# A change to a kernel

A Trainium2 kernel in Tile. Each change is traced through the code before it is run; then its result is given, and at the end why.

## The inputs

From the reference program:

~~~python
kernel_name = 'mk_adj_resnorm_d2_adj_512_70ba11'
def setup_inputs(seed: int = 0):
    np.random.seed(seed)
    _w = jnp.asarray
    def _rec_inputs():
        import jax
        import jax.numpy as jnp
        _gk = jax.random.key(seed)
        x = -0.0005207 + 1.001 * jax.random.normal(jax.random.fold_in(_gk, 1), (64, 256, 512), jnp.float32)
        _a = jax.random.bernoulli(jax.random.fold_in(_gk, 2), 0.0625, (64, 256, 256))
        _a = jnp.logical_or(_a, jnp.eye(256, dtype=bool))
        _af = _a.astype(jnp.float32)
        adj = _af
        _nm = jnp.ones((64, 256), dtype=bool)
        nodemask = _nm
        return x, adj, nodemask
    x, adj, nodemask = _rec_inputs()
    def _L0_gnn_setup():
        import jax, jax.numpy as jnp
        import numpy as np
        N = 4096
        F_IN = 512
        UNITS = 64
        HEADS = 8
        NEG_BIG = -10000000000.0
        key = jax.random.key(seed)
        ks = jax.random.split(key, 7)
        X = jax.random.normal(ks[0], (1, N, F_IN), dtype=jnp.float32)
        A = (jax.random.uniform(ks[1], (1, N, N)) < 0.008).astype(jnp.float32)
        A = jnp.maximum(A, jnp.eye(N, dtype=jnp.float32)[None])
        glorot = lambda k, shp: jax.random.uniform(k, shp, jnp.float32, -1.0, 1.0) * jnp.sqrt(6.0 / (shp[-2] + shp[-1]))
        W = glorot(ks[2], (HEADS, F_IN, UNITS))
        b = jnp.zeros((HEADS, UNITS), dtype=jnp.float32)
        a_self = glorot(ks[3], (HEADS, UNITS, 1))[..., 0]
        a_neigh = glorot(ks[4], (HEADS, UNITS, 1))[..., 0]
        return {'X': X, 'A': A, 'W': W, 'b': b, 'a_self': a_self, 'a_neigh': a_neigh}
    _L0_gnn_all = _L0_gnn_setup()
    _L0_gnn_in = {k: v for k, v in _L0_gnn_all.items() if k in ('W', 'b', 'a_self', 'a_neigh', )}
    del _L0_gnn_all
    def _L1_gnn_setup():
        import jax, jax.numpy as jnp
        import numpy as np
        HEADS = 8
        DIM_HEAD = 64
        LA = 0.33
        LD = 0.33
        LG = 0.33
        key = jax.random.key(seed)
        ks = jax.random.split(key, 6)
        B, N, D = (4, 1024, 512)
        inner = HEADS * DIM_HEAD
        x = jax.random.normal(ks[0], (B, N, D), jnp.float32)
        mask = jax.random.uniform(ks[1], (B, N)) < 0.9
        adjacency_mat = (jax.random.uniform(ks[2], (B, N, N)) < 0.05).astype(jnp.float32)
        distance_mat = jax.random.uniform(ks[3], (B, N, N), jnp.float32) * 5.0
        W_qkv = jax.random.normal(ks[4], (D, inner * 3), jnp.float32) * 0.02
        W_out = jax.random.normal(ks[5], (inner, D), jnp.float32) * 0.02
        b_out = jnp.zeros((D,), jnp.float32)
        return {'x': x, 'mask': mask, 'adjacency_mat': adjacency_mat, 'distance_mat': distance_mat, 'W_qkv': W_qkv, 'W_out': W_out, 'b_out': b_out}
    _L1_gnn_all = _L1_gnn_setup()
    _L1_gnn_in = {k: v for k, v in _L1_gnn_all.items() if k in ('W_qkv', 'W_out', 'b_out', )}
    del _L1_gnn_all
    return {
        "x": x,
        "adj": adj,
        "nodemask": nodemask,
        "L0_gnn_W": _L0_gnn_in["W"],
        "L0_gnn_b": _L0_gnn_in["b"],
        "L0_gnn_a_self": _L0_gnn_in["a_self"],
        "L0_gnn_a_neigh": _L0_gnn_in["a_neigh"],
        "L1_gnn_W_qkv": _L1_gnn_in["W_qkv"],
        "L1_gnn_W_out": _L1_gnn_in["W_out"],
        "L1_gnn_b_out": _L1_gnn_in["b_out"],
    }
~~~

## The kernel

This version passes the check below. Parts that the changes do not touch are left out, as marked.

~~~python
from contextlib import ExitStack
import concourse.bass as bass
import concourse.tile as tile
from concourse import mybir
from concourse.masks import make_identity
from concourse._compat import with_exitstack
FT = mybir.dt.float32
BF = mybir.dt.bfloat16
U8 = mybir.dt.uint8
AF = mybir.ActivationFunctionType
ALU = mybir.AluOpType
AX = mybir.AxisListType
@with_exitstack
def kernel_body(
    ctx: ExitStack,
    tc: tile.TileContext,
    x: bass.AP,
    adj: bass.AP,
    nodemask: bass.AP,
    w0: bass.AP,
    b0: bass.AP,
    a_self: bass.AP,
# ... lines 23 to 27 left out
):
    nc = tc.nc
    P = 128
    NB, N, F = x.shape
    H, _, U = w0.shape
    T = N // P
    C = F // P
    HG = H // 2
    UA = U + 1
    UX = U + 2
    NEG = 1e10
    HIDE = 2.0**100
    TINY = 1e-30
    LA = 0.33
    L_BOTH = 0.33
    EPS = 1e-5
    consts = ctx.enter_context(tc.tile_pool(name="consts", bufs=1))
    io = ctx.enter_context(tc.tile_pool(name="io", bufs=3))
    work = ctx.enter_context(tc.tile_pool(name="work", bufs=2))
    small = ctx.enter_context(tc.tile_pool(name="small", bufs=4))
    dram = ctx.enter_context(
        tc.tile_pool(name="dram", bufs=3, space=bass.MemoryType.DRAM)
    )
    psum = ctx.enter_context(
        tc.tile_pool(name="psum", bufs=2, space=bass.MemoryType.PSUM)
    )
    def ps_tile(shape, name):
        return psum.tile(shape, FT, tag="mm", name=name, bufs=4)
    matmul = nc.tensor.matmul
    def transpose(dst, src):
        nc.tensor.transpose(dst, src, ident[: src.shape[0], : src.shape[0]])
    traced, last = set(), {}
    def in_order():
        new = []
        for ins in reversed(nc.cur_bb.bb.instructions):
            if ins.name in traced:
                break
            traced.add(ins.name)
            new.append(ins)
        for ins in reversed(new):
            if ins.engine in last:
                tc.add_manual_dep(
                    ins,
                    last[ins.engine],
                    mybir.DependencyInfo(
                        mybir.DependencyClass.NoSync, mybir.DependencyReason.DATA
                    ),
                    reason="order of the source",
                )
            last[ins.engine] = ins.name
    X, XB, ADJB, MROW = {}, {}, {}, {}
    B = 32
    Q = P // B
    def load_blocks(dst, src):
        for q in range(Q):
            nc.sync.dma_start(
                dst[q * B : (q + 1) * B],
                src.rearrange("(k r) (c q s) -> q r c k s", r=B, q=Q, s=B)[q],
            )
    def transpose_blocks(dst, src):
        nc.vector.transpose(
            dst.rearrange("p c n -> p (c n)"), src.rearrange("p c k s -> p (c k s)")
        )
    def load(b):
        XB[b] = io.tile([P, C, N // B, B], FT, tag="xb", name=f"xb_{b}", bufs=1)
        load_blocks(XB[b], x[b])
    def load_adj(b):
        ADJB[b] = io.tile([P, T, N // B, B], FT, tag="adj", name=f"adj_{b}", bufs=1)
        load_blocks(ADJB[b], adj[b])
        MROW[b] = io.tile([P, N], U8, tag="mask", name=f"mask_{b}", bufs=4)
        nc.sync.dma_start(MROW[b], nodemask[b].partition_broadcast(P))
    def load_rows(b):
        X[b] = io.tile([P, T, F], FT, tag="x", name=f"x_{b}", bufs=1)
        nc.sync.dma_start(X[b], x[b].rearrange("(t p) f -> p t f", p=P))
    mask_sb = io.tile([NB, N], U8, tag="mask", name="mask_sb", bufs=4)
    nc.sync.dma_start(mask_sb, nodemask)
    X[0] = io.tile([P, T, F], FT, tag="x", name="x_0", bufs=1)
# ... lines 105 to 107 left out
    wf_sb = consts.tile([P, 7, C2, HG, UX], FT, name="wf_sb")
    wf12 = work.tile([P, C2, HG, UX], FT, tag="p", name="wf12", bufs=4)
    wf = [[wf_sb[:, 0], wf12], [wf_sb[:, 1], wf_sb[:, 2]]]
    def load_wf(engine, g):
        for c in range(C):
            engine.dma_start(
                wf[c // C2][g][:, c % C2, :, :U],
                w0[g * HG : (g + 1) * HG, c * P : (c + 1) * P, :].rearrange("h p u -> p h u"),
            )
    load_wf(nc.scalar, 0)
    a_bc = io.tile([P, 2, H, U], FT, tag="x1", name="a_bc", bufs=3)
# ... lines 119 to 124 left out
    acol = small.tile([P, 2, HG], FT, tag="acol", name="acol", bufs=1)
    for k, a in enumerate((a_self, a_neigh)):
        nc.sync.dma_start(acol[:, k, :], a.rearrange("(g r) u -> (r u) g", r=2))
    a2 = consts.tile([P, HG, 2, 2], FT, name="a2")
    nc.vector.memset(a2, 0.0)
    b0_bc = consts.tile([P, H, UX], FT, name="b0_bc")
# ... lines 131 to 135 left out
    wqk_sb = consts.tile([P, 7, C2, F], FT, name="wqk_sb")
    wv_sb = consts.tile([P, 7, C2, F2], FT, name="wv_sb")
    bo_bc = consts.tile([P, F], FT, name="bo_bc")
    wo_sb = consts.tile([P, C, F], FT, name="wo_sb")
    ident = consts.tile([P, P], FT, name="ident")
    make_identity(nc, ident)
    sel = work.tile([H, H + 1, P], FT, tag="rb", name="sel", bufs=1)
# ... lines 143 to 146 left out
    eps = consts.tile([P, 1], FT, name="eps")
    nc.vector.memset(eps, EPS)
    neg = consts.tile([P, 1], FT, name="neg")
    nc.vector.memset(neg, -NEG)
    ones = consts.tile([P, P // 4], FT, name="ones")
    nc.vector.memset(ones, 1.0 / LA)
    mhalf = consts.tile([P, T], FT, name="mhalf")
    nc.vector.memset(mhalf, -0.5)
    maskf = work.tile([NB, N], FT, tag="adjT", name="maskf", bufs=1)
    nc.vector.tensor_copy(maskf, mask_sb)
    pm = ps_tile([P, T, NB], "pm")
    for t in range(T):
        transpose(pm[:, t, :], maskf[:, t * P : (t + 1) * P])
    hide = consts.tile([P, T, NB], FT, name="hide")
    nc.vector.tensor_scalar(hide, pm, -1.0, HIDE, op0=ALU.add, op1=ALU.mult)
    m33 = consts.tile([P, T, NB], FT, name="m33")
    nc.vector.tensor_scalar_mul(m33, pm, L_BOTH)
    maskz = io.tile([NB, N], FT, tag="hb", name="maskz", bufs=1)
    nc.vector.transpose(maskz, maskf)
    def right_factors(w, w12):
        w11, w21, w22, m1, m2, m3, m4 = (w[:, i] for i in range(7))
        nc.vector.tensor_add(m3, w22, w12)
        nc.vector.tensor_sub(m2, m3, w11)
        nc.vector.tensor_sub(m1, w11, w12)
        nc.vector.tensor_sub(m4, w21, m2)
    rowmask = consts.tile([P, NB // B, N // B, B], FT, name="rowmask")
    def load_rowmask():
        for g in range(NB // B):
            for k in range(Q):
                nc.sync.dma_start(
                    rowmask[k * B : (k + 1) * B, g].rearrange("p i b -> p (i b)"),
                    maskz[g * B : (g + 1) * B, :],
                )
    def load_weights1():
        wk1 = work.tile([P, C2, F], FT, tag="p", name="wk1", bufs=4)
        wv12 = work.tile([P, C2, F2], FT, tag="both", name="wv12", bufs=4)
        parts = w_qkv.rearrange("(k c p) (h s u) -> s k c p h u", k=2, p=P, s=3, u=U)
        def get(dst, s, k, heads=slice(0, H)):
            for c in range(C2):
                nc.sync.dma_start(
                    dst[:, c].rearrange("p (h u) -> p h u", u=U), parts[s, k, c][:, heads]
                )
# ... lines 189 to 196 left out
        def combine(part):
            q1, q2, s1, s2, s3, s4, k2 = (wqk_sb[:, i] for i in range(7))
            if part == 0:
                nc.vector.tensor_add(s1, wk1, k2)
                nc.vector.tensor_sub(s2, s1, q1)
            elif part == 1:
                nc.vector.tensor_sub(s3, q1, wk1)
            elif part == 2:
                nc.vector.tensor_sub(s4, q2, s2)
            else:
                right_factors(wv_sb, wv12)
            in_order()
# ... lines 209 to 211 left out
    def left_factors(sums, hT):
        t1, t2, t3, t4 = (sums[:, i] for i in range(4))
        nc.vector.tensor_sub(t1, hT[:, k1, n2], hT[:, k1, n1])
        nc.vector.tensor_sub(t2, hT[:, k2, n2], t1)
        nc.vector.tensor_sub(t3, hT[:, k2, n2], hT[:, k1, n2])
        nc.vector.tensor_sub(t4, hT[:, k2, n1], t2)
    BANK = dict(p1="chain", p6="chain", p7="chain", p4="chain", p2="alone", p5="pair", p3="pair")
    FIRST = ("p1", "p2", "p5")
    COPIES = dict(p1=11, p6=12, p7=22, p4=21)
    ADDED = {11: "alone", 22: "pair", 12: "pair"}
    def seven(name, shape, matmuls, out):
        banks = {}
        def product(p):
            if p in FIRST:
                banks[BANK[p]] = ps_tile(shape, f"{name}_{p}")
            dst = banks[BANK[p]]
            todo = matmuls(p, dst)
# ... lines 229 to 239 left out
        def add(i):
            nc.vector.tensor_add(out[i], banks[ADDED[i]], out[i])
        return product, add
    def seven_rows(name, hT, sums, w, shape, out):
        left = dict(
            p1=hT[:, k1, n1],
            p2=hT[:, k2, n1],
            p6=sums[:, 1],
            p5=sums[:, 2],
            p7=sums[:, 0],
            p3=sums[:, 3],
            p4=hT[:, k2, n2],
        )
        right = dict(p1=0, p2=1, p6=4, p5=3, p7=5, p3=2, p4=6)
        return seven(
            name,
            shape,
            lambda p, d: [(d, left[p][:, c], w[:, right[p], c]) for c in range(C2)],
            out,
        )
    class LayerNorm:
        def __init__(self, src, b, what):
            self.src = src
            self.sums, self.nmean, self.rstd, self.shift = (
                small.tile([P, T], FT, tag=name, name=f"{name}_{what}_{b}")
                for name in ("sums", "nmean", "rstd", "shift")
            )
        def mean(self, ts=slice(0, T)):
            nc.gpsimd.tensor_scalar_mul(self.nmean[:, ts], self.sums[:, ts], -1.0 / F)
        def squares(self, ts=slice(0, T)):
            for t in range(ts.start, ts.stop):
                junk = small.tile([P, F], BF, tag="junk", name="junk", bufs=1)
                nc.scalar.activation(
                    junk,
                    self.src[:, t, :],
                    AF.Square,
                    bias=self.nmean[:, t : t + 1],
                    accum_out=self.rstd[:, t : t + 1],
                )
            rstd = self.rstd[:, ts]
            nc.gpsimd.tensor_scalar(
                rstd, rstd, 1.0 / F, EPS, op0=ALU.mult, op1=ALU.add
            )
            nc.gpsimd.tensor_tensor(rstd, rstd, mhalf[:, ts], op=ALU.pow)
            nc.gpsimd.tensor_mul(self.shift[:, ts], self.nmean[:, ts], rstd)
        def apply(self, ts=slice(0, T)):
            for t in range(ts.start, ts.stop):
                nc.scalar.activation(
                    self.src[:, t, :],
                    self.src[:, t, :],
                    AF.Identity,
                    bias=self.shift[:, t : t + 1],
                    scale=self.rstd[:, t : t + 1],
                )
    V0, GB, CCOL, AT, CT = {}, {}, {}, {}, {}
    WA = {}
    def attention_vectors(g, step):
        if step == 0:
            pw = ps_tile([P, C, P], f"pw_{g}")
            for c in range(C):
                for r in range(2):
                    matmul(
                        pw[r * U : (r + 1) * U, c, :],
                        wf[c // C2][g // 2][:, c % C2, 2 * (g % 2) + r, :U],
                        ident,
                        start=True,
                        stop=True,
                    )
            wT = WA[g] = work.tile([P, C, P], FT, tag="both", name=f"wT_{g}", bufs=4)
            nc.scalar.copy(wT, pw)
        if step == 1:
            if g == 0:
                for r in range(2):
                    rows = slice(r * U, (r + 1) * U)
                    nc.vector.tensor_copy(
                        a2[rows, :, r, :].rearrange("p g s -> p s g"), acol[rows]
                    )
            if g < 2:
                pwa = psum.tile([P, C, 4], FT, tag="sc", name=f"pwa_{g}", bufs=2)
            else:
                pwa = ps_tile([P, C, 4], f"pwa_{g}")
            WA[g, "logits"] = pwa
            for c in range(C):
                matmul(pwa[:, c, :], WA[g][:, c, :], a2[:, g], start=True, stop=True)
        if step == 2:
            pwa = WA[g, "logits"]
            for k in range(2):
                nc.vector.tensor_copy(
                    wf[k][g // 2][:, :, 2 * (g % 2) : 2 * (g % 2) + 2, U:],
                    pwa[:, k * C2 : (k + 1) * C2, :].rearrange("p c (r s) -> p c r s", r=2),
                )
        in_order()
    XT, XC = {}, {}
    def turned(b):
        def transposes():
            XT[b] = work.tile([P, C, N], FT, tag="xT", name=f"xT_{b}")
            transpose_blocks(XT[b], XB[b])
        def sums():
            XC[b] = work.tile([P, 4, C2, P], FT, tag="xC", name=f"xC_{b}", bufs=1)
            left_factors(XC[b], XT[b])
        return dict(xT=transposes, xC=sums)
    def proj0(b):
        if b == 0:
            XT[b] = work.tile([P, C, N], FT, tag="xT", name=f"xT_{b}")
        xT, xC = XT[b], XC.get(b)
        V0[b] = work.tile([P, T, H, UX], FT, tag="v0", name=f"v0_{b}", bufs=1)
        if b > 1:
            gb = work.tile([P, H, N + 1], FT, tag="gb", name=f"gb_{b}", bufs=1)
            GB[b] = [gb[:, h, :N] for h in range(H)]
        CCOL[b] = small.tile([P, T, H], FT, tag="ccol", name=f"ccol_{b}", bufs=2)
        pa = work.tile([P, T, N], FT, tag="adjT", name=f"adjT_{b}", bufs=1)
        FAR = {}
        def far():
            AT[b] = work.tile([P, T, N], FT, tag="at", name=f"at_{b}", bufs=1)
            FAR[0] = work.tile([P, T, N], FT, tag="far", name=f"far_{b}", bufs=1)
            nc.scalar.activation(FAR[0], pa, AF.Exp, scale=-1.0)
            nc.scalar.activation(AT[b], pa, AF.Exp, bias=neg, scale=NEG)
            mrow = small.tile([P, N], FT, tag="mf", name=f"mf_{b}", bufs=1)
            nc.scalar.copy(mrow, MROW[b])
            FAR[1] = mrow
        def shared():
            mrow = FAR[1]
            CT[b] = work.tile([P, T, N], FT, tag="ct", name=f"ct_{b}", bufs=3)
            nc.vector.tensor_add(CT[b], pa, FAR[0])
            for j in range(T):
                nc.vector.scalar_tensor_tensor(
                    CT[b][:, j, :],
                    CT[b][:, j, :],
                    m33[:, j, b : b + 1],
                    mrow,
                    op0=ALU.mult,
                    op1=ALU.mult,
                )
            even = work.tile([P, N], FT, tag="far", name=f"even_{b}", bufs=1)
            nc.vector.tensor_scalar(
                even, mrow, -LA / N, LA / N, op0=ALU.mult, op1=ALU.add
            )
            nc.vector.tensor_add(
                CT[b], CT[b], even.unsqueeze(1).to_broadcast([P, T, N])
            )
        def from_rows():
            for t in range(T):
                pt = ps_tile([P, C, P], f"pt_{b}_{t}")
                for c in range(C):
                    transpose(pt[:, c, :], X[b][:, t, c * P : (c + 1) * P])
                nc.scalar.copy(xT[:, :, t * P : (t + 1) * P], pt)
        def rows():
            pr = ps_tile([H, 2, N], f"pr_{b}")
            for s in range(2):
                for t in range(T):
                    transpose(pr[:, s, t * P : (t + 1) * P], V0[b][:, t, :, U + s])
            grow = small.tile([H, N + 1], FT, tag="grow", name=f"grow_{b}", bufs=1)
            nb = small.tile([H, 1], FT, tag="nb", name=f"nb_{b}", bufs=2)
            nc.vector.tensor_reduce(grow[:, N : N + 1], pr[:, 1, :], AX.X, ALU.max)
            nc.vector.tensor_scalar_mul(nb, grow[:, N : N + 1], -0.8)
            ROW.update(logits=pr, rows=grow, shift=nb)
        def broadcast():
            grow = ROW["rows"]
            nc.scalar.activation(
                grow[:, :N], ROW["logits"][:, 0, :], AF.Exp, bias=ROW["shift"], scale=-0.8
            )
            nc.vector.tensor_scalar(
                grow[:, :N], grow[:, :N], 1.0, TINY, op0=ALU.min, op1=ALU.max
            )
            gs = dram.tile([H, N + 1], FT, tag="gs", name=f"gs_{b}")
# ... lines 405 to 409 left out
        ROW = {}
        def maxima():
            ps = ps_tile([H, 2, N], f"pr_{b}")
            for s in range(2):
                for t in range(T):
                    transpose(ps[:, s, t * P : (t + 1) * P], V0[b][:, t, :, U + s])
            grow = small.tile([H, N + 1], FT, tag="grow", name=f"grow_{b}", bufs=1)
            nb = small.tile([H, 1], FT, tag="nb", name=f"nb_{b}", bufs=2)
# ... lines 418 to 420 left out
            diag = small.tile([H, H], FT, tag="diag", name=f"diag_{b}", bufs=1)
            nc.vector.tensor_scalar_mul(diag, ident[:H, :H], grow[:, N : N + 1])
            ROW["max"] = ps_tile([P, H], f"pn_{b}")
            matmul(ROW["max"], sel[:, H, :], diag, start=True, stop=True)
            ROW["rows"] = grow
        def factors():
# ... lines 427 to 431 left out
            for g in range(2):
                pg = psum.tile([P, HG, N], FT, tag="sc", name=f"pg_{b}_{g}", bufs=2)
# ... lines 434 to 442 left out
        def columns():
            nd = small.tile([P, T, H], FT, tag="nd", name=f"nd_{b}", bufs=2)
            nc.vector.tensor_sub(
                nd,
                V0[b][:, :, :, U + 1],
                (gb[:, :, N] if b > 1 else ROW["max"])
                .unsqueeze(1)
                .to_broadcast([P, T, H]),
            )
            nc.scalar.activation(CCOL[b], nd, AF.Exp, scale=0.8)
            nc.scalar.activation(V0[b][:, :, :, U], nd, AF.Exp, scale=0.2)
        def halves(t, g):
            return V0[b][:, t, g * HG : (g + 1) * HG]
        product, add = None, None
        if b > 1:
            product, add = seven_rows(
                f"pf_{b}",
                xT,
                xC,
                wf_sb,
                [P, HG, UX],
                {10 * (t + 1) + g + 1: halves(t, g) for t in range(T) for g in range(2)},
            )
        def bias():
            nc.vector.tensor_add(
                V0[b], V0[b], b0_bc.unsqueeze(1).to_broadcast([P, T, H, UX])
            )
        PF = {}
        def features(t, g):
            pf = PF[t, g] = ps_tile([P, HG, UX], f"pf_{b}_{t}_{g}")
            for c in range(C):
                matmul(
                    pf[:, :, :cols],
                    xT[:, c, t * P : (t + 1) * P],
                    wf[c // C2][g][:, c % C2, :, :cols],
                    start=(c == 0),
                    stop=(c == C - 1),
                )
        cols = U if b == 0 else UX
        def logits(t, g):
            prod = work.tile([P, 2, HG, U], FT, tag="pT", name=f"prod_{t}_{g}", bufs=4)
            nc.vector.tensor_mul(
                prod,
                PF[t, g][:, :, :U].unsqueeze(1).to_broadcast([P, 2, HG, U]),
                a_bc[:, :, g * HG : (g + 1) * HG, :],
            )
            nc.vector.tensor_reduce(
                halves(t, g)[:, :, U:].rearrange("p h s -> p s h"), prod, AX.X, ALU.add
            )
        def copied(t, g):
            nc.vector.tensor_add(
                halves(t, g)[:, :, :cols],
                PF.pop((t, g))[:, :, :cols],
                b0_bc[:, g * HG : (g + 1) * HG, :cols],
            )
        def scaled(h):
            for t in range(T):
                nc.scalar.activation(
                    V0[b][:, t, h, :U],
                    V0[b][:, t, h, :U],
                    AF.Copy,
                    scale=V0[b][:, t, h, U : U + 1],
                )
        return dict(
            copied=copied,
            logits=logits,
            maxima=maxima,
            factors=factors,
            product=product,
            add=add,
            bias=bias,
            xT_rows=from_rows,
            aT=lambda: transpose_blocks(pa, ADJB[b]),
            rows=rows,
            broadcast=broadcast,
            columns=columns,
            far=far,
            shared=shared,
            features=features,
            scaled=scaled,
        )
    X1, NORM = {}, {}
    def attend0(b):
        pT = {}
        def weights(h):
            tag = "pT" if h < HG else "both" if b > 1 or h > HG + 1 else "p"
            pT[h] = work.tile([P, T, N], FT, tag=tag, name=f"pT_{b}_{h}", bufs=4)
            for j in range(T):
                nc.vector.scalar_tensor_tensor(
                    pT[h][:, j, :],
                    GB[b][h],
                    CCOL[b][:, j, h : h + 1],
                    AT[b][:, j, :],
                    op0=ALU.max,
                    op1=ALU.mult,
                )
        AV = {}
        def product(g, t):
            if t == 0:
                AV[g] = psum.tile([P, T, F], FT, tag="sc", name=f"av0_{b}_{g}", bufs=2)
            av = AV[g][:, t, : HG * UA].rearrange("p (h u) -> p h u", u=UA)
            half = P // 2
            for k in range(HG):
                h = g * HG + k
                for j in range(T):
                    for r in range(2):
                        i = t * P + r * half
                        matmul(
                            av[r * half : (r + 1) * half, k, :],
                            pT[h][:, j, i : i + half],
                            V0[b][:, j, h, :UA],
                            start=(j == 0),
                            stop=(j == T - 1),
                        )
        def norm0(g, t):
            if b not in X1:
                X1[b] = io.tile([P, T, F], FT, tag="x1", name=f"x1_{b}", bufs=3)
            av = AV[g][:, t, : HG * UA].rearrange("p (h u) -> p h u", u=UA)
            rec = small.tile([P, HG], FT, tag="rec", name=f"rec0_{b}_{g}_{t}")
            nc.vector.reciprocal(rec, av[:, :, U])
            s = slice(g * HG * U, (g + 1) * HG * U)
            nc.vector.tensor_mul(
                X1[b][:, t, s].rearrange("p (h u) -> p h u", u=U),
                av[:, :, :U],
                rec.unsqueeze(2).to_broadcast([P, HG, U]),
            )
        def end(ts=slice(0, T)):
            if ts.start == 0:
                NORM["l0", b] = LayerNorm(X1[b], b, "l0")
            ln = NORM["l0", b]
            for t in range(ts.start, ts.stop):
                nc.vector.scalar_tensor_tensor(
                    X1[b][:, t, :],
                    X1[b][:, t, :],
                    0.0,
                    X[b][:, t, :],
                    op0=ALU.max,
                    op1=ALU.add,
                    accum_out=ln.sums[:, t : t + 1],
                )
            ln.mean(ts)
            if ts.stop == T:
                X.pop(b)
        return dict(
            weights=weights,
            product=product,
            norm0=norm0,
            end=end,
            squares=lambda *ts: NORM["l0", b].squares(*ts),
            norm=lambda *ts: NORM["l0", b].apply(*ts),
        )
    QK, V1 = {}, {}
    def proj1(b):
        hT = work.tile([P, C, N], FT, tag="xT", name=f"hT_{b}")
        hC = work.tile([P, 4, C2, P], FT, tag="hC", name=f"hC_{b}", bufs=1)
        QK[b] = work.tile([P, HG, 2, N], FT, tag="qk", name=f"qk_{b}", bufs=1)
        V1[b] = work.tile([P, T, H, U], FT, tag="v1", name=f"v1_{b}")
        if b > 0:
            hb = io.tile([P, C, N // B, B], FT, tag="hb", name=f"hb_{b}", bufs=1)
            hs = dram.tile([N, F], FT, tag="hs", name=f"hs_{b}")
        right = dict(
            p1=hT[:, k1, n1],
            p2=hT[:, k2, n1],
            p6=hC[:, 1],
# ... lines 607 to 610 left out
        )
        left = dict(p1=0, p2=1, p6=3, p5=2, p7=4, p3=5, p4=6)
        qk, qk_add = seven(
            f"pq_{b}",
# ... lines 615 to 640 left out
        def rows_to_blocks():
            nc.sync.dma_start(hs.rearrange("(t p) f -> p t f", p=P), X1[b])
            load_blocks(hb, hs)
        def transposes():
            transpose_blocks(hT, hb)
            left_factors(hC, hT)
        PT = {}
        def from_rows(t):
            ph = ps_tile([P, C, P], f"ph_{b}_{t}")
            for c in range(C):
                transpose(ph[:, c, :], X1[b][:, t, c * P : (c + 1) * P])
            nc.scalar.copy(hT[:, :, t * P : (t + 1) * P], ph)
        return dict(
# ... lines 654 to 658 left out
            qk_add=qk_add,
            values=v,
            v_add=v_add,
        )
    PROBS, REC = {}, {}
    def softmax1(b):
        PROBS[b] = [
            work.tile([P, 2, T, N], FT, tag="p", name=f"p_{b}_{g}", bufs=4)
            for g in range(HG)
        ]
        both = {}
        def scores(g):
            pz = psum.tile([P, 2, T, N], FT, tag="sc", name=f"pz_{b}_{g}", bufs=2)
# ... lines 672 to 690 left out
        def pairs(g):
            p = PROBS[b][g]
            both[g] = work.tile([P, 2, N], FT, tag="both", name=f"both_{b}_{g}", bufs=4)
            nc.vector.scalar_tensor_tensor(
                both[g], p[:, :, 0, :], TINY, p[:, :, 1, :], op0=ALU.add, op1=ALU.add
            )
        def sums(pd, g):
            for r in range(2):
                k = 2 * (g % 2) + r
                matmul(
                    pd[k * 32 : (k + 1) * 32, g // 2, :],
                    ones,
                    both[g][:, r, :],
                    start=True,
                    stop=True,
                    tile_position=(0, 32 * k),
                )
        PD = {}
        def row_sums():
            pd = ps_tile([P, 2, N], f"pd_{b}")
            for g in range(HG):
                sums(pd, g)
            PD[0] = pd
        def invert():
            K = 2 * N // B
            zd = work.tile([P, K, B], FT, tag="far", name=f"zd_{b}", bufs=1)
# ... lines 717 to 719 left out
            inv = small.tile([P, K], FT, tag="inv", name=f"inv_{b}", bufs=2)
# ... lines 721 to 727 left out
            rec = work.tile([P, 2, N], FT, tag="rec1", name=f"rec1_{b}", bufs=1)
# ... lines 729 to 734 left out
            REC[b] = work.tile([P, 4, 2, N], FT, tag="rb", name=f"rb_{b}", bufs=1)
            rs = dram.tile([4, 2, N], FT, tag="rs", name=f"rs_{b}")
# ... lines 737 to 742 left out
    def attend1(b):
        if b < NB - 1:
            oT = work.tile([P, C, N], FT, tag="oT", name=f"oT_{b}", bufs=1)
        else:
            oT = io.tile([P, C, N], FT, tag="x", name=f"oT_{b}", bufs=1)
        av = {}
        def weights(g):
            p, k = PROBS[b][g], 2 * (g % 2)
            nc.vector.tensor_mul(
                p,
                p,
                REC[b][:, k : k + 2, g // 2, :]
                .unsqueeze(2)
                .to_broadcast([P, 2, T, N]),
            )
            nc.vector.tensor_add(
                p, p, CT[b].unsqueeze(1).to_broadcast([P, 2, T, N])
            )
        def values(g):
            if g % 2 == 0:
                av[0] = ps_tile([P, 2, N], f"av1_{b}_{g}")
            for j in range(T):
                for r in range(2):
# ... lines 766 to 790 left out
        LAST = {}
        def last_values():
            raw = psum.tile([P, HG, N], FT, tag="sc", name="raw", bufs=2)
# ... lines 794 to 805 left out
            common = psum.tile([P, HG, N], FT, tag="sc", name="common", bufs=2)
# ... lines 807 to 814 left out
                    )
            LAST["common"] = common
            sel = work.tile([P, Q, U], FT, tag="gb", name="heads", bufs=1)
            nc.vector.tensor_copy(sel, ident[:, 0:P:B].unsqueeze(2).to_broadcast([P, Q, U]))
            LAST["sel"] = sel
        def last_scaled():
            for i in range(HG // 2):
                both = slice(2 * i, 2 * i + 2)
                pr = ps_tile([P, 2, N], f"recs_{i}")
                for q in range(2):
                    matmul(
                        pr[:, q, :],
                        LAST["sel"][:, 2 * q : 2 * q + 2, :].rearrange("p k u -> p (k u)"),
                        REC[b][:, i, :],
                        start=True,
                        stop=True,
                    )
                nc.vector.tensor_mul(oT[:, both, :], pr, oT[:, both, :])
                nc.vector.tensor_add(
                    oT[:, both, :], LAST["common"][:, both, :], oT[:, both, :]
                )
        def residual():
            nc.vector.tensor_add(
                X1[b], X1[b], bo_bc.unsqueeze(1).to_broadcast([P, T, F])
            )
        def project(t):
            po = ps_tile([P, F], f"po_{b}_{t}")
            for c in range(C):
                matmul(
                    po,
                    oT[:, c, t * P : (t + 1) * P],
                    wo_sb[:, c, :],
                    start=(c == 0),
                    stop=(c == C - 1),
                )
            sum_up(po, t)
        def store(ts=None):
            if ts is not None:
                NORM["l1", b].apply(ts)
                nc.sync.dma_start(
                    out[b].rearrange("(t p) f -> p t f", p=P)[:, ts], X1[b][:, ts]
                )
                return
            NORM.pop(("l1", b)).apply()
            nc.sync.dma_start(out[b].rearrange("(t p) f -> p t f", p=P), X1[b])
        return dict(
            weights=weights,
            residual=residual,
            values=values,
            last_values=last_values,
            last_scaled=last_scaled,
            project=project,
            squares=lambda *ts: NORM["l1", b].squares(*ts),
            store=store,
        )
    stages = dict(
        turned=turned, proj0=proj0, attend0=attend0, proj1=proj1, softmax1=softmax1, attend1=attend1
    )
    S = {}
    def do(stage, b, step, *args):
        if 0 <= b < NB:
            if (stage, b) not in S:
                S[stage, b] = stages[stage](b)
            S[stage, b][step](*args)
            in_order()
    def start():
        tiles = [slice(t, t + 1) for t in range(T)]
        do("proj0", 0, "xT_rows")
        for g in range(2):
            for t in range(T):
                do("proj0", 0, "features", t, g)
                do("proj0", 0, "logits", t, g)
                do("proj0", 0, "copied", t, g)
            if g == 0:
                do("proj0", 0, "aT")
                load_adj(1)
                do("proj0", 0, "far")
        for step in range(3):
            attention_vectors(0, step)
            attention_vectors(1, step)
        do("proj0", 0, "maxima")
        attention_vectors(2, 0)
        do("turned", 1, "xT")
        do("proj0", 0, "columns")
        do("proj0", 0, "factors")
        attention_vectors(3, 0)
        for h in range(HG):
            do("proj0", 0, "scaled", h)
            do("attend0", 0, "weights", h)
        attention_vectors(2, 1)
        attention_vectors(3, 1)
        attention_vectors(2, 2)
        attention_vectors(3, 2)
        do("proj0", 1, "features", 0, 0)
        do("proj0", 1, "features", 0, 1)
        do("attend0", 0, "product", 0, 0)
        do("attend0", 0, "product", 0, 1)
        for h in range(HG, H):
            do("proj0", 0, "scaled", h)
            do("attend0", 0, "weights", h)
        do("proj0", 1, "features", 1, 0)
        do("attend0", 0, "product", 1, 0)
        do("attend0", 0, "product", 1, 1)
        do("proj0", 1, "features", 1, 1)
        do("attend0", 0, "norm0", 0, 0)
        do("attend0", 0, "norm0", 0, 1)
        combine_weights1(0)
        do("attend0", 0, "norm0", 1, 0)
        do("attend0", 0, "end", tiles[0])
        do("attend0", 0, "squares", tiles[0])
        do("attend0", 0, "norm0", 1, 1)
        do("attend0", 0, "end", tiles[1])
        do("attend0", 0, "squares", tiles[1])
        do("attend0", 0, "norm", tiles[0])
        for t in range(T):
            for g in range(2):
                do("proj0", 1, "copied", t, g)
        load_rows(1)
        do("proj0", 1, "maxima")
        do("proj0", 1, "columns")
        do("proj0", 0, "shared")
        do("proj0", 1, "aT")
        do("proj1", 0, "from_rows", 0)
        do("attend0", 0, "norm", tiles[1])
        do("proj1", 0, "qk", "p1")
        do("proj1", 0, "from_rows", 1)
        do("proj1", 0, "hC")
        do("proj1", 0, "qk", "p2")
        do("proj0", 1, "far")
        do("proj0", 1, "factors")
        combine_weights1(1)
        combine_weights1(2)
        load(2)
        load_adj(2)
        do("proj1", 0, "qk_add", 11)
        do("proj1", 0, "qk", "p6")
        for h in range(HG):
            do("proj0", 1, "scaled", h)
            do("attend0", 1, "weights", h)
        do("proj1", 0, "qk", "p5")
        do("proj1", 0, "qk", "p7")
        do("proj1", 0, "qk_add", 22)
        combine_weights1(3)
        for h in range(HG, H):
            do("proj0", 1, "scaled", h)
            do("attend0", 1, "weights", h)
        do("proj1", 0, "qk", "p4")
        do("proj1", 0, "qk", "p3")
        do("proj1", 0, "qk_add", 12)
        right_factors(wf_sb, wf12)
        in_order()
    def attention0_beside_projections1(b):
        if b > 1:
            do("attend1", b - 3, "squares")
            do("proj1", b - 1, "qk", "p1")
            do("proj1", b - 1, "qk", "p2")
            do("proj0", b, "columns")
            do("proj1", b - 1, "qk", "p6")
            for h in range(HG):
                do("proj0", b, "scaled", h)
                do("attend0", b, "weights", h)
            do("attend1", b - 3, "store")
            do("proj1", b - 1, "qk_add", 11)
            do("proj1", b - 1, "qk", "p5")
            do("proj1", b - 1, "qk", "p7")
            for h in range(HG, H):
                do("proj0", b, "scaled", h)
                do("attend0", b, "weights", h)
            do("proj1", b - 1, "qk_add", 22)
            do("attend1", b - 2, "weights", 0)
            do("proj1", b - 1, "qk", "p4")
            do("proj1", b - 1, "qk", "p3")
            do("proj1", b - 1, "qk_add", 12)
        for g in range(2):
            for t in range(T):
                do("attend0", b, "product", g, t)
        do("attend1", b - 2, "weights", 1)
        do("attend0", b, "norm0", 0, 0)
        do("attend0", b, "norm0", 0, 1)
        if b == 1:
            do("turned", b + 1, "xT")
            do("turned", b + 1, "xC")
            do("proj0", b, "shared")
            load_rowmask()
            nc.sync.dma_start(bo_bc, b_out.partition_broadcast(P))
            nc.sync.dma_start(wo_sb, w_out.rearrange("(c p) f -> p c f", p=P))
            in_order()
        if b + 2 < NB:
            load(b + 2)
        do("proj1", b - 1, "values", "p1")
        do("proj1", b - 1, "values", "p2")
        do("attend0", b, "norm0", 1, 0)
        do("attend0", b, "norm0", 1, 1)
        do("attend0", b, "end")
        do("proj1", b - 1, "v_add", 11)
        do("proj1", b - 1, "values", "p6")
        do("proj1", b - 1, "values", "p5")
        do("proj1", b - 1, "values", "p7")
        do("proj1", b - 1, "v_add", 22)
        do("proj0", b + 1, "product", "p1")
        do("proj1", b - 1, "values", "p4")
        do("proj0", b + 1, "product", "p6")
        do("proj1", b - 1, "values", "p3")
        do("attend0", b, "squares")
        do("attend1", b - 2, "weights", 2)
        do("proj1", b - 1, "v_add", 12)
        do("proj0", b + 1, "product", "p5")
        do("proj0", b + 1, "product", "p7")
        do("attend0", b, "norm")
        do("proj1", b, "blocks")
        if b + 1 < NB:
            load_rows(b + 1)
        do("proj0", b + 1, "add", 22)
        do("proj0", b + 1, "product", "p2")
        do("proj0", b + 1, "add", 11)
        do("proj0", b + 1, "aT")
        if b + 2 < NB:
            load_adj(b + 2)
        do("proj0", b + 1, "product", "p4")
        do("proj0", b + 1, "far")
        do("proj0", b + 1, "product", "p3")
        do("attend1", b - 2, "weights", 3)
        do("proj0", b + 1, "add", 12)
    def attention1_beside_projections0(b):
        do("softmax1", b - 1, "scores", 0)
        do("proj0", b + 1, "shared")
        do("softmax1", b - 1, "both", 0)
        do("softmax1", b - 1, "scores", 1)
        do("softmax1", b - 1, "both", 1)
        do("proj0", b + 1, "bias")
        if b + 2 < NB:
            do("turned", b + 2, "xT")
        for g in range(HG):
            do("attend1", b - 2, "values", g)
        do("softmax1", b - 1, "scores", 2)
        do("softmax1", b - 1, "scores", 3)
        do("proj0", b + 1, "rows")
        do("softmax1", b - 1, "both", 2)
        do("softmax1", b - 1, "both", 3)
        do("proj0", b + 1, "broadcast")
        do("attend1", b - 2, "residual")
        do("attend1", b - 2, "project", 0)
        do("proj1", b, "hT")
        do("attend1", b - 2, "project", 1)
        do("softmax1", b - 1, "sums")
        do("softmax1", b - 1, "invert")
        if b + 2 < NB:
            do("turned", b + 2, "xC")
        ps_tile([P, F], f"turn_{b}")
    def end():
        b = NB - 1
        do("proj1", b, "qk", "p1")
        do("attend1", b - 2, "squares")
        do("attend1", b - 2, "store")
        do("proj1", b, "qk", "p2")
        do("proj1", b, "qk_add", 11)
        do("proj1", b, "qk", "p6")
        do("attend1", b - 1, "weights", 0)
        do("proj1", b, "qk", "p5")
        do("proj1", b, "qk", "p7")
        do("proj1", b, "qk_add", 22)
        do("attend1", b - 1, "weights", 1)
        do("proj1", b, "qk", "p4")
        do("proj1", b, "qk", "p3")
        do("proj1", b, "qk_add", 12)
        do("attend1", b - 1, "weights", 2)
        do("attend1", b - 1, "weights", 3)
        do("attend1", b - 1, "values", 0)
        do("attend1", b - 1, "values", 1)
        do("attend1", b - 1, "residual")
        do("attend1", b, "residual")
# ... lines 1086 to 1088 left out
        do("softmax1", b, "both", 1)
        do("proj1", b, "values", "p1")
        do("proj1", b, "values", "p2")
        do("proj1", b, "v_add", 11)
        do("attend1", b - 1, "values", 2)
        do("attend1", b - 1, "values", 3)
        do("softmax1", b, "scores", 2)
        do("softmax1", b, "both", 2)
        do("softmax1", b, "scores", 3)
        do("softmax1", b, "both", 3)
        do("proj1", b, "values", "p6")
        do("proj1", b, "values", "p5")
        do("proj1", b, "values", "p7")
        do("proj1", b, "v_add", 22)
        do("proj1", b, "values", "p4")
        do("proj1", b, "values", "p3")
        do("proj1", b, "v_add", 12)
        do("softmax1", b, "sums")
# ... lines 1107 to 1110 left out
        do("attend1", b - 1, "project", 1)
        do("attend1", b - 1, "squares")
        do("attend1", b - 1, "store")
        tiles = [slice(t, t + 1) for t in range(T)]
        for t in range(T):
            do("attend1", b, "project", t)
            do("attend1", b, "squares", tiles[t])
        for t in range(T):
            do("attend1", b, "store", tiles[t])
    in_order()
    load(1)
    combine_weights1 = load_weights1()
    start()
    for b in range(1, NB):
        attention0_beside_projections1(b)
        attention1_beside_projections0(b)
    end()
_INS = [
    "x",
# ... lines 1130 to 1139 left out
def kernel(**inputs):
# ... lines 1141 to 1147 left out
    for name in _INS:
# ... lines 1149 to 1152 left out
        args.append(
            nc.dram_tensor(
# ... lines 1155 to 1160 left out
    args.append(
        nc.dram_tensor(
# ... lines 1163 to 1170 left out
~~~

## The check

Each version is built for the chip and then run in the instruction-level simulator with its race detector on. The run must end, and the outputs must be finite and agree with the reference within bounds. A version can fail by a data race, a semaphore race, a deadlock, NaN or inf, wrong values, a read of memory that it has not written, or a refusal by the build. The simulator fills memory that was never written with NaN and refuses most reads of bytes that still belong to an earlier tile. Tile gives a tile its slot at its first write; tiles of one tag take their slots in the order in which the code first writes them, while other ready work may be reordered; a deadlock over slots is found when the kernel is built.

## Change 1, to the kernel above

~~~diff
--- before.py
+++ after.py
@@ -314,11 +314,7 @@
                     nc.vector.tensor_copy(
                         a2[rows, :, r, :].rearrange("p g s -> p s g"), acol[rows]
                     )
-            if g < 2:
-                pwa = psum.tile([P, C, 4], FT, tag="sc", name=f"pwa_{g}", bufs=2)
-            else:
-                pwa = ps_tile([P, C, 4], f"pwa_{g}")
-            WA[g, "logits"] = pwa
+            pwa = WA[g, "logits"] = ps_tile([P, C, 4], f"pwa_{g}")
             for c in range(C):
                 matmul(pwa[:, c, :], WA[g][:, c, :], a2[:, g], start=True, stop=True)
         if step == 2:
@@ -526,7 +522,10 @@
         pT = {}
         def weights(h):
             tag = "pT" if h < HG else "both" if b > 1 or h > HG + 1 else "p"
-            pT[h] = work.tile([P, T, N], FT, tag=tag, name=f"pT_{b}_{h}", bufs=4)
+            if (b, h) == (0, H - 1):
+                pT[h] = work.tile([P, T, N], FT, tag="rec1", name=f"pT_{b}_{h}", bufs=1)
+            else:
+                pT[h] = work.tile([P, T, N], FT, tag=tag, name=f"pT_{b}_{h}", bufs=4)
             for j in range(T):
                 nc.vector.scalar_tensor_tensor(
                     pT[h][:, j, :],
@@ -889,42 +888,37 @@
                 do("proj0", 0, "aT")
                 load_adj(1)
                 do("proj0", 0, "far")
-        for step in range(3):
-            attention_vectors(0, step)
-            attention_vectors(1, step)
+        attention_vectors(0, 0)
+        attention_vectors(1, 0)
         do("proj0", 0, "maxima")
-        attention_vectors(2, 0)
         do("turned", 1, "xT")
         do("proj0", 0, "columns")
         do("proj0", 0, "factors")
-        attention_vectors(3, 0)
-        for h in range(HG):
+        for h in range(H):
             do("proj0", 0, "scaled", h)
             do("attend0", 0, "weights", h)
+        for g in range(2):
+            for t in range(T):
+                do("attend0", 0, "product", g, t)
+        for t in range(T):
+            for g in range(2):
+                do("attend0", 0, "norm0", g, t)
+            do("attend0", 0, "end", tiles[t])
+            do("attend0", 0, "squares", tiles[t])
+        attention_vectors(0, 1)
+        attention_vectors(1, 1)
+        attention_vectors(2, 0)
+        attention_vectors(3, 0)
+        attention_vectors(0, 2)
+        attention_vectors(1, 2)
+        combine_weights1(0)
         attention_vectors(2, 1)
         attention_vectors(3, 1)
         attention_vectors(2, 2)
         attention_vectors(3, 2)
-        do("proj0", 1, "features", 0, 0)
-        do("proj0", 1, "features", 0, 1)
-        do("attend0", 0, "product", 0, 0)
-        do("attend0", 0, "product", 0, 1)
-        for h in range(HG, H):
-            do("proj0", 0, "scaled", h)
-            do("attend0", 0, "weights", h)
-        do("proj0", 1, "features", 1, 0)
-        do("attend0", 0, "product", 1, 0)
-        do("attend0", 0, "product", 1, 1)
-        do("proj0", 1, "features", 1, 1)
-        do("attend0", 0, "norm0", 0, 0)
-        do("attend0", 0, "norm0", 0, 1)
-        combine_weights1(0)
-        do("attend0", 0, "norm0", 1, 0)
-        do("attend0", 0, "end", tiles[0])
-        do("attend0", 0, "squares", tiles[0])
-        do("attend0", 0, "norm0", 1, 1)
-        do("attend0", 0, "end", tiles[1])
-        do("attend0", 0, "squares", tiles[1])
+        for t in range(T):
+            for g in range(2):
+                do("proj0", 1, "features", t, g)
         do("attend0", 0, "norm", tiles[0])
         for t in range(T):
             for g in range(2):
@@ -982,6 +976,7 @@
                 do("attend0", b, "weights", h)
             do("proj1", b - 1, "qk_add", 22)
             do("attend1", b - 2, "weights", 0)
+            do("proj1", b - 1, "values", "p1")
             do("proj1", b - 1, "qk", "p4")
             do("proj1", b - 1, "qk", "p3")
             do("proj1", b - 1, "qk_add", 12)
@@ -1001,7 +996,8 @@
             in_order()
         if b + 2 < NB:
             load(b + 2)
-        do("proj1", b - 1, "values", "p1")
+        if b == 1:
+            do("proj1", b - 1, "values", "p1")
         do("proj1", b - 1, "values", "p2")
         do("attend0", b, "norm0", 1, 0)
         do("attend0", b, "norm0", 1, 1)
~~~

### Trace

1. Hunks in the diff's order.
 - Hunk 1: `pwa` for g = 0, 1 leaves PSUM tag "sc" (bufs 2) for "mm" (bufs 4).
 - Hunk 2: `pT_0_7` leaves work tag "both" for "rec1" (bufs 1).
 - Hunk 3: in `start()`, the order of attention vectors, batch 0 weights, products, norms and batch 1 features.
 - Hunk 4: for b > 1, `values "p1"` of batch b-1 is issued before `qk "p4"`, which takes an "mm" bank earlier.
 - Hunk 5: the old `values "p1"` stays only for b == 1.
 `load_weights1`, `maxima`, `factors`, `seven` and `proj1` are partly left out.

2. Hunk 1, shape and bank. `[P, C, 4]` with C = 4 is 16 fp32 per partition, inside one 2 KiB bank. "mm" tiles are at most `[P, 512]` fp32, one bank each; "sc" tiles are up to `[P, 2, T, N]`, 1024 fp32, two banks each. So 4 + 2·2 = 8 banks, unchanged. The matmuls write four disjoint column groups with `start=True, stop=True` each. The Trainium skill says that such a start clears bits over the bank, not data, and nothing accumulates here, so the four results stand.

3. Hunk 3, "mm" slots by hand. Batch 0 features write pf_0_0_0, pf_0_1_0, pf_0_0_1, pf_0_1_1, each read by `logits` and popped by `copied` in the next calls. Then pw_0 and pw_1, each emptied by `nc.scalar.copy(wT, pw)`. `maxima` writes pr_0 and pn_0; `columns` reads pn_0, its last printed use. After the products come pwa_0, pwa_1, pw_2, pw_3: four tiles. pw_2 and pw_3 are freed by their copies, pwa_0 and pwa_1 by `attention_vectors(0, 2)` and `(1, 2)`. Then pwa_2 and pwa_3, freed by step 2.
 Then pf_1_0_0, pf_1_0_1, pf_1_1_0, pf_1_1_1 fill all four slots. Does anything need a fifth before `copied` of batch 1? Between stands only `do("attend0", 0, "norm", tiles[0])`, a ScalarE activation on X1. `copied` then pops all four, before `maxima` of batch 1. No wait points forward in the source.

4. Hunk 3, "sc" slots. pg_0_0 and pg_0_1 now come first, with no pwa before them. It is not printed whether `GB[0][h]` lies in pg itself; take the worse case, that both slots are held until `weights` has read them. `weights` 0 to 7 now all precede `product(0, 0)`, so av0_0_0 and av0_0_1 find released slots. `norm0` for all (g, t) reads them before batch 1's `factors`, which writes pg_1_0. Every release precedes the next request.

5. Hunks 2 and 3, tag "both", four slots. In `load_weights1`, wv12 is created; its last reader is `right_factors(wv_sb, wv12)` in `combine_weights1(3)`, late in `start()`. Its load is in left-out lines; count it as held throughout. Then wT_0 and wT_1 make three. Neither is released now before the weights, since `attention_vectors(0, 1)` is after the products. pT_0_6 takes the fourth.
 Would pT_0_7 be the fifth? It would, and its release lies after the wait; but the branch `(b, h) == (0, H - 1)` sends it to "rec1". Next wT_2 needs a slot: `attention_vectors(0, 1)` and `(1, 1)`, the readers of wT_0 and wT_1, stand earlier, and pT_0_6 is spent too. wT_3 likewise. pT_1_6 and pT_1_7 come after `combine_weights1(3)` and after step 1 of g = 2, 3. A slot from the free pool is always available, with wv12 parked in one.

6. Tag "rec1". pT_0_7 is `[P, T, N]` = 2·256·4 = 2048 bytes per partition; `rec1_{b}` is `[P, 2, N]`, also 2048 bytes. The space does not grow. The first `rec1_0` is in `softmax1(0)`'s `invert`, called in the iteration b = 1, after `product(1, t)` of batch 0 has read pT_0_7. The name in `pT[7]` is the one `product` reads, so the operand is right.

7. Tags "p" and "pT". "p": wf12, wk1, pT_0_4, pT_0_5 are four. wk1 is read last at `combine_weights1(2)`, wf12 at `right_factors(wf_sb, wf12)`. pT_1_4 and pT_1_5 need pT_0_4 and pT_0_5 released; `product(1, t)` for batch 0 precedes them. "pT": four `prod` tiles, consumed by `tensor_reduce`, then pT_0_0 to pT_0_3, freed by `product(0, t)` before batch 1's weights.

8. Data in the new order. Are the logit columns `U:` of wf written before batch 1's `features` with `cols = UX`? Step 2 for g = 0, 1 and for g = 2, 3 all precede the new feature loop, and `wf[k][g // 2]` covers both halves. Step 1 at g = 0 fills `a2` for every g before any pwa matmul, and WA holds wT then pwa under distinct keys.
 For batch 0, `cols = U`, so these columns are not needed early. `right_factors(wf_sb, wf12)` still runs last. V0 has bufs 1: V0[1] is first written by `copied`, after batch 0's products have read V0[0].

9. Norms of batch 0. For t = 0: `norm0(0, 0)`, `norm0(1, 0)` write columns 0 to 255 and 256 to 511 of row tile 0, then `end(tiles[0])` reads them and creates the LayerNorm; `squares` reads `nmean` column 0 after `ln.mean(ts)`. For t = 1 the same with `NORM["l0", 0]` already present, and `X.pop(0)` at `ts.stop == T`. Then `load_rows(1)` reuses the "x" slot. "rec" has four slots for four `rec0` tiles. `norm` of tile 0 and tile 1 stay after their squares.

10. Hunks 4 and 5, count and inputs. For b = 1 the early call lies within `if b > 1`, so only the guarded late call runs: once. For b = 2 to 63 only the early one: once. Batch 63 is served by `end()`. The operand hT was written by `do("proj1", b, "hT")` of the previous iteration, and `qk` already reads it; wv_sb by its loads and `combine_weights1(3)`. V1 has bufs 2: V1[b-1] replaces V1[b-3], whose reader `attend1(b-3)` `values` ran in the preceding iteration; so its first write, if it is p1's copy, meets a free slot.

11. Hunk 4, banks. At the early call the qk banks are chain, alone, pair. `qk_add 11` has read alone, so at most chain and pair are held, and the values chain makes three of four. Does the values p1 break the qk chain? It writes its own bank under another `seven` dictionary, so `first_mm` there clears nothing of qk's. Then `qk "p4"`, `qk "p3"`, `qk_add 12` free the rest. Values alone and pair, then pf chain of b+1 after `v_add 22`, meet at most values chain and pair held, since `v_add 11` is done. By rotation too, the fifth tile follows qk chain and the sixth qk alone, both released earlier in source.

12. Queue order. `in_order()` chains each engine in source order, and steps 3 to 11 find every slot release and data write earlier in source than its waiter. Cross-engine waits therefore cannot close a cycle among the printed lines. Tile derives the semaphores for the moved accesses.

13. Weighing. No fault stands. The riskiest access is pT_0_6 in the last "both" slot while wv12, wT_0 and wT_1 are held; it closes through the "rec1" line for h = 7 and the position of `attention_vectors(0, 1)` before `attention_vectors(2, 0)`. The residue is a hidden "both" tile in left-out lines of `load_weights1`. The forecast is that the version passes.

Verdict before the run: it passes the check (chance of passing: 87 in 100).

### Result

The version passed the check. It also gave the right result on a Trainium2 chip.

## Why change 1 passed

A near version deadlocked:

~~~text
DeadlockException: Deadlock detected!
Tile x_1_498 (needed by I-499, InstDMACopy from kernel.py::101) is waiting for a slot of tag 'x' of pool 'io' (bufs=1); all of that tag's slots are held by x_0_74.
Tile av0_0_1_352 (needed by I-353, InstMatmult from kernel.py::546) is waiting for a slot of tag 'sc' of pool 'psum' (bufs=2); all of that tag's slots are held by av0_0_0_319, pg_0_1_274.
Tile pT_0_7_316 (needed by I-317, InstTensorScalarPtr from kernel.py::527) is waiting for a slot of tag 'both' of pool 'work' (bufs=4); all of that tag's slots are held by pT_0_6_311, wT_0_235, wT_1_246, wv12_143.
[cut]
~~~

From that version to this one:

~~~diff
--- before.py
+++ after.py
@@ -523,5 +523,8 @@
         def weights(h):
             tag = "pT" if h < HG else "both" if b > 1 or h > HG + 1 else "p"
-            pT[h] = work.tile([P, T, N], FT, tag=tag, name=f"pT_{b}_{h}", bufs=4)
+            if (b, h) == (0, H - 1):
+                pT[h] = work.tile([P, T, N], FT, tag="rec1", name=f"pT_{b}_{h}", bufs=1)
+            else:
+                pT[h] = work.tile([P, T, N], FT, tag=tag, name=f"pT_{b}_{h}", bufs=4)
             for j in range(T):
                 nc.vector.scalar_tensor_tensor(
~~~

The riskiest point is tag "both" of pool "work", with 4 slots. While batch 0's weights are formed, the near version's message lists all four as held: wv12_143, wT_0_235, wT_1_246, pT_0_6_311. Change 1 moves `attention_vectors(0, 1)` and `attention_vectors(1, 1)`, whose matmuls read wT_0 and wT_1, behind batch 0's products.

A fifth "both" tile for h = 7 would therefore close a cycle. pT_0_7 waits for a slot. The matmuls that would free wT_0 and wT_1 stand behind the products on the tensor engine, in the order recorded by `in_order()`. The message shows av0_0_1 waiting for an "sc" slot held by av0_0_0 and pg_0_1. Likely pg_0_1 stays held because the weights for h = 7 still have to read it; the lines of `factors` are partly left out. Products with g = 1 also read pT_0_7 itself. x_1 waiting for x_0 is likely downstream, since `end` reads `X[b]`.

The line that prevents this is `tag="rec1"` under `if (b, h) == (0, H - 1)`, the only difference from the near version. That slot is free: rec1_0 is first written in `invert`, after the products have read pT_0_7. The rule comes from the message and the code: a tile may not wait for a slot whose release is ordered behind that wait.

The trace in hindsight. The forecast was right. Step 5 decided it: wv12, wT_0, wT_1 and pT_0_6 fill "both", and the "rec1" branch keeps pT_0_7 out. The near version's message lists exactly those four.

Step 7 has one false statement: "wk1 is read last at `combine_weights1(2)`". Part 2 runs `nc.vector.tensor_sub(s4, q2, s2)`; the last read in the printed code is part 1, `nc.vector.tensor_sub(s3, q1, wk1)`. The release is earlier than stated, so the conclusion holds.

Step 4's worst case is supported: pg_0_1 was still held at the deadlock. Step 5's assumption that wv12 is held, and step 13's doubt about a hidden "both" tile at that point, are settled by the same list. Steps 10 and 11 rested partly on left-out lines of `proj1` and `seven`; the pass supports them.

To carry over. When reordering moves the reader of a tile behind later work on the same engine, count that tile as still holding its slot, and check that no new tile of its tag for which no slot is then left must be written before that reader can run.
